# A change to a kernel

A Trainium2 kernel in raw Bass. Each change is traced through the code before it is run; then its result is given, and at the end why.

## The inputs

From the reference program:

~~~python
kernel_name = 'mk_vit_tower_cls_d1_tok_img768_r4_33856c'
~~~

The reference program's inputs, by name, type and shape:

~~~text
x: float32 [64, 224, 224, 3]
cls_tok: float32 [1, 1, 192]
L0_tok_W: float32 [3840, 192]
L0_tok_b: float32 [192]
L0_attn_ww1: float32 [2304, 192]
L0_attn_ww2: float32 [192, 768]
L0_attn_bb2: float32 [192]
L0_attn_sx1: float32 []
L0_attn_zx1: float32 []
L0_attn_sw1: float32 []
L0_attn_zw1: float32 []
L0_attn_sq: float32 []
L0_attn_zq: float32 []
L0_attn_sk: float32 []
L0_attn_zk: float32 []
L0_attn_sa: float32 []
L0_attn_za: float32 []
L0_attn_sv: float32 []
L0_attn_zv: float32 []
L0_attn_sx2: float32 []
L0_attn_zx2: float32 []
L0_attn_sw2: float32 []
L0_attn_zw2: float32 []
L0_ffn_w_in: float32 [1024, 192]
L0_ffn_g_in: float32 [192]
L0_ffn_w_out: float32 [192, 512]
L0_ffn_g_out: float32 [512]
~~~

## The kernel

This version passes the check below. Parts that the changes do not touch are left out, as marked.

~~~python
import concourse.bass as bass
from concourse import mybir
from contextlib import ExitStack
def vit_tower_kernel(nc, xt, w_tok, tok_b, cls_tok, w1t, w2t, bb2, quant, w_in_t, g_in, w_out_t, g_out,
                     h_res, x_int, z_row, out):
    fp32, bf16, i16, i32 = mybir.dt.float32, mybir.dt.bfloat16, mybir.dt.int16, mybir.dt.int32
    ALU = mybir.AluOpType
    ACT = mybir.ActivationFunctionType
    AX = mybir.AxisListType
    B, N, D = out.shape
    HEADS, DH = 12, 64
    INNER = HEADS * DH
    KH = D // 2
    TOK = [(0, 128), (128, N - 128)]
    R1 = N - 128
# ... lines 16 to 18 left out
    HID = g_out.shape[0]
    PACK = 6
    LN_EPS, RMS_EPS, Q_EPS = 1e-5, 1e-6, 1e-5
    SX1, ZX1, SW1, ZW1, SQ, ZQ, SK, ZK, SA, ZA, SV, ZV, SX2, ZX2, SW2, ZW2 = range(16)
    ctx = ExitStack()
    with ctx:
        def sb(name, shape, dt):
            return ctx.enter_context(nc.sbuf_tensor(name, shape, dt))
        def sem(name):
            return ctx.enter_context(nc.semaphore(name))
        def wait(eng, s, value):
            if isinstance(value, int) and value <= 0:
                return
            eng.wait_ge(s, value)
        def wait_apart(eng, s, value):
            wait(eng, s, value)
            if not isinstance(value, int):
                eng.sem_inc(s_apart[eng.engine], 1)
        psum = ctx.enter_context(nc.psum_tensor("psum", [128, 8, 512], fp32))
        ident = sb("ident", [128, 128], bf16)
# ... lines 39 to 41 left out
        inv = sb("inv", [128, 16], fp32)
        zi = sb("zi", [128, 16], i32)
        zr = sb("zr", [128, 16], fp32)
        lo = sb("lo", [128, 16], fp32)
        hi = sb("hi", [128, 16], fp32)
        prod = sb("prod", [128, 8], fp32)
        fac = sb("fac", [128, 8], fp32)
        F_Q, F_K, F_V, F_EXP, F_O, F_Y = range(6)
        tokb = sb("tokb", [128, D], fp32)
        bb2b = sb("bb2b", [128, D], fp32)
        ginb = sb("ginb", [128, D], fp32)
        goutb = sb("goutb", [128, HID], fp32)
# ... lines 54 to 63 stand in the diff
        wmix = big[:, NR + NF:NR + NF + ND].rearrange("p (a b c) -> p a b c", a=2, b=2)
        xring = big[:, o_x:o_h].rearrange("p (a b) -> p a b", a=PACK)
        hb, hp = [big[:, o_h + k * NH:o_h + (k + 1) * NH].rearrange("p (a b c) -> p a b c", a=2, b=PACK)
# ... lines 67 to 70 left out
        rstd = sb("rstd", [128, PACK], fp32)
        rs = sb("rs", [128, 2, PACK], fp32)
        xi = big[:, o_xi:o_xb].bitcast(i16).rearrange("p (a b) -> p a b", a=PACK)
# ... lines 74 to 90 stand in the diff
        ex = big[:, 0:6 * HN].rearrange("p (i t h n) -> p i t h n", i=3, t=2, h=HEADS)
        zb = big[:, 6 * HN:8 * HN].rearrange("p (i h n) -> p i h n", i=2, h=HEADS)
        o_pt, n_pt = 8 * HN, 2 * HEADS * (N + 1)
        pT = big[:, o_pt:o_pt + n_pt].bitcast(bf16).rearrange("p (i t h n) -> p i t h n", i=2, t=2, h=HEADS)
# ... lines 95 to 97 left out
        sa_hot = sb("sa_hot", [128, 3, 32], fp32)
        pi = sb("pi", [128, 2, HEADS, N + 1], i16)
        oi = sb("oi", [128, 2, 6, N], i16)
        ob = sb("ob", [128, 6, N + 1], bf16)
        att = sb("att", [128, 2, 2, D], fp32)
        s_quant = sem("quant_loaded")
        s_apart = {e: sem(f"waited_{n}") for n, e in enumerate(
# ... lines 105 to 108 left out
        s_stepp = sem("pool_constant_step")
# ... lines 110 to 115 left out
        s_x = [sem(f"x_loaded_{s}") for s in range(PACK)]
# ... lines 117 to 121 left out
        s_rstd = sem("rstd_ready")
        s_rs = sem("rstd_over_s_ready")
        s_xi = sem("x_int16_ready")
# ... lines 125 to 133 stand in the diff
        s_exp = sem("exp_done")
        s_zsum = sem("softmax_summed")
        s_pad = sem("softmax_sum_padded")
        s_zt = sem("softmax_sum_turned")
# ... lines 138 to 142 left out
        s_pb = sem("probs_quantised")
        s_ob = sem("heads_quantised")
        s_added = [sem(f"attention_added_{p}") for p in range(2)]
# ... lines 146 to 174 left out
        def folds():
            for c in range(KC):
                halves = [(2 * c + half) // 3 for half in range(2)]
                parts = [(0, 128)] if c not in MIXED else [(0, 64), (64, 128)]
                for (p0, p1), quadrant in zip(parts, halves):
# ... lines 180 to 190 left out
                    yield both, wraw[p0:p1, c, 0, :], by_none
                    yield w[2], both, by_col
                    yield col, both, by_row
# ... lines 194 to 224 stand in the diff
            return [(-1, 1), (0, 0)], [(B - 1, (B - 1) % 2), (B, B % 2)]
# ... lines 226 to 238 stand in the diff
        st3 = sb("st3", [128, 2, 2, 6], fp32)
        mv3 = sb("mv3", [128, 2, 2, 2], fp32)
        zc = sb("zc", [128, 2, 2, D], fp32)
# ... lines 242 to 244 left out
        xflat = xring[:, :, :].rearrange("p a b -> p (a b)")
        yg = xflat[:, 0:4 * HID].rearrange("p (a b c) -> p a b c", a=2, b=2)
        silu, yy = [xflat[:, 2 * k * HID:2 * (k + 1) * HID].rearrange("p (a b) -> p a b", a=2) for k in (2, 3)]
# ... lines 248 to 254 stand in the diff
        def val(which, par, k, rows, n=None):
            return pt[0:rows, which, par, k, 0:n]
        def pair_of(t):
            def pair(lag):
# ... lines 259 to 271 left out
                step(t, t % 2)
        def pair_rows(dram, j, rows, n):
            return dram[bass.ds(j * 256, rows * n), :].rearrange("(a p) d -> p a d", p=rows)
# ... lines 275 to 281 stand in the diff
            img = dram[half * HB:(half + 1) * HB, :, :]
            if along_x:
                return img[:, bass.ds(t0, 4), :]
            return img[:, t0:t0 + 3 * GRID + 1:GRID, :]
        @block.sync
        def _(sp):
            sp.dma_start(wraw[:, :, :, :], w_tok).then_inc(s_wraw, 16)
            sp.dma_start(sc[:, :], quant.partition_broadcast(128)).then_inc(s_quant, 16)
# ... lines 290 to 295 stand in the diff
                    sp.dma_start(xring[:, s, :], xt[bass.ds(PACK * i + s, 1), :, :]
                                 .rearrange("a p n -> p (a n)")).then_inc(s_x[s], 16)
            load_pack(0)
            with sp.Fori(1, P_IN) as i:
                load_pack(i)
            for i in range(P_IN, LAST):
                load_pack(i)
# ... lines 303 to 316 stand in the diff
                    for g in range(3):
                        sp.dma_start(z_row[g, :, :], zinv[g:128:32, 0:N]).then_inc(s_zrow, 16)
                    wait_apart(sp, s_zrow, 48 * b)
                    wait_apart(sp, s_pi, 2 * b - 4)
                    for g in range(3):
# ... lines 322 to 328 stand in the diff
            def pair_step(t, par):
                if at := pair_of(t)(0):
                    r, n = at
                    wait_apart(sp, s_t["zc"], t - 1)
                    sp.dma_start(tin[0:r, par, 0:n, :], pair_rows(h_att, t, r, n)).then_inc(s_t3[par], 16)
            over_pairs(sp, pair_step)
            for p in range(2):
                sp.wait_ge(s_t3o[p], loads_of(NPAIR - 1 - (NPAIR - 1 - p) % 2, p))
# ... lines 337 to 343 stand in the diff
                act.wait_ge(s_xb, i + 1)
                act.wait_ge(s_hp, i + 1)
                for s in range(PACK):
                    g, half = s // 2, s % 2
# ... lines 348 to 351 left out
            def load_weight(n):
                w = (w1t, w2t, w_in_t, w_out_t)[n]
                wait(act, s_stage_free, n)
# ... lines 355 to 361 left out
            for i in range(PEEL, LAST):
                if (i - PEEL) in (0, 1, 3):
                    load_weight((0, 1, 3).index(i - PEEL) + 1)
                border = [(0, 1, True), (GRID - 1, 1, True), (1, 0, False), (1, GRID - 1, False)]
                store_pack(i, i % 2, *((i + 1, 1, True) if i < P_IN else border[i - P_IN]))
# ... lines 367 to 373 stand in the diff
                act.dma_start(dram[:, 0, :], src[0:B, 0, 2, :]).then_inc(s_st1[0], 16)
            def added(image, par):
# ... lines 376 to 415 stand in the diff
            factor = {}
            for k, name in ((F_Q, "q"), (F_K, "k"), (F_V, "v"), (F_EXP, "exp"), (F_O, "o"), (F_Y, "y")):
                factor[k] = act.alloc_register("factor_" + name)
                act.reg_load(factor[k], fac[0:1, k:k + 1].bitcast(i32))
            def image_step(b, par, tri):
                n = 0
                for u in range(U1):
                    U = U1 * b + u
                    if exists(b, 0):
                        g, t, r = u // 2, u % 2, TOK[u % 2][1]
                        act.wait_ge(s_scores, U + 1)
                        wait(act, s_pi, 2 * b - 5 + t)
                        act.activation(ex[0:r, tri, t, 4 * g:4 * g + 4, :].rearrange("p (a h) n -> p a h n", a=2),
                                       psum[0:r, 2 * t:2 * t + 2, 0:2 * N]
                                       .rearrange("p a (h n) -> p a h n", h=2), ACT.Exp,
                                       scale=factor[F_EXP]).then_inc(s_exp, 1)
# ... lines 432 to 435 left out
            def pair_step(t, par):
                pair, oth = pair_of(t), 1 - par
# ... lines 438 to 449 left out
                if at := pair(3):
                    r, n = at
                    for a in range(n):
                        act.wait_ge(s_t["hid"], 2 * (t - 3) + a + 1)
                        wait(act, s_t["y"], 2 * (t - 4) + a + 1)
                        act.activation(silu[0:r, a, :], psum[0:r, 2 * a + 1, :], ACT.Silu,
                                       scale=pt[0:r, 0, oth, F_, a:a + 1]).then_inc(s_t["silu"], 1)
                if at := pair(4):
# ... lines 458 to 460 left out
                    for a in range(n):
                        ins = act.activation(yi3[0:r, a, :], yg[0:r, par, a, :], ACT.Copy,
                                             scale=pt[0:r, 1, par, S_, a:a + 1])
# ... lines 464 to 502 left out
        def _(pool):
# ... lines 504 to 507 left out
            pool.wait_ge(s_stepp, 4)
            nc.gpsimd.affine_select(out=ident[:, :], in_=ident[:, :], compare_op=ALU.not_equal, fill=1.0,
                                    base=0, pattern=[[-1, 128]], channel_multiplier=1).then_inc(s_stepp, 1)
            pool.wait_ge(s_wraw, 16)
            for count, (dst, one, two) in enumerate(folds()):
                if two is None:
                    pool.wait_ge(s_weff0, 4)
                    nc.gpsimd.tensor_copy(dst, one).then_inc(s_weffe, 1)
                else:
                    nc.gpsimd.tensor_tensor(dst, one, two, ALU.add).then_inc(s_weffe, 1)
# ... lines 518 to 520 left out
            def pack_factors(i, par, k, s0, s1, r):
# ... lines 522 to 530 left out
                if not isinstance(i, int) or i > 1:
                    wait_apart(pool, s_st1[par], 16 * PACK * (i - par))
# ... lines 533 to 537 left out
            with pool.Fori(0, LAST // 2 - 1) as i:
                for par in range(2):
                    pack_factors(2 * i + 2 + par, par, 2 * i + 2 + par, 0, PACK, 128)
# ... lines 541 to 552 stand in the diff
                if at := pair(4):
                    r, n = at
                    wait_apart(pool, s_t["square"], t - 3)
                    wait_apart(pool, s_t["y_factors"], t - 5)
                    g.tensor_scalar(val(1, par, MS, r, n), val(1, par, T_, r, n), 1.0 / HID, RMS_EPS,
                                    ALU.mult, ALU.add).then_inc(s_t["yms"], 1)
# ... lines 559 to 561 left out
                if at := pair(0):
# ... lines 563 to 565 left out
                    g.tensor_scalar(val(0, par, MS, r, n), mv3[0:r, par, 0:n, 1], 1.0 + RMS_EPS,
                                    LN_EPS * RMS_EPS, ALU.mult, ALU.add).then_inc(s_t["vareps"], 1)
# ... lines 568 to 570 left out
                if at := pair(3):
                    r, n = at
                    for a in range(n):
                        pool.wait_ge(s_t["y"], 2 * (t - 3) + a + 1)
                        if a == 0:
                            wait(pool, s_t["yi"], t - 4)
# ... lines 577 to 580 left out
        def _(dve):
            v = nc.vector
            dve.wait_ge(s_wraw, 16)
            for k in range(1, 5):
                v.tensor_tensor(weff[:, 0, :, :], wraw[:, :, 0, :] if k == 1 else weff[:, 0, :, :],
                                wraw[:, :, k, :], ALU.add).then_inc(s_weff0, 1)
# ... lines 587 to 589 left out
            def const(ins):
                ins.then_inc(s_step, 1)
                n[0] += 1
                dve.wait_ge(s_step, n[0])
# ... lines 594 to 607 left out
            const(v.tensor_tensor(col(fac, F_O), col(prod, 2), col(inv, SX2), ALU.mult))
            const(v.tensor_tensor(col(fac, F_Y), col(sc, SX2), col(sc, SW2), ALU.mult))
            dve.wait_ge(s_bias, 80)
# ... lines 611 to 617 stand in the diff
            const(v.memset(sa_hot[:, :, :], 0.0))
            for g in range(3):
                const(v.tensor_copy(sa_hot[:, g, g:g + 1], col(sc, SA)))
            def clip(dst, src, s, r, which):
                return v.tensor_scalar(dst, src, lo[0:r, which:which + 1], hi[0:r, which:which + 1],
                                       ALU.max, ALU.min)
            def slot_stats(k, s, par, r, tile=None):
                if tile is None:
                    v.tensor_copy(hb[0:r, par, s, :], clsb[0:r, :]).then_inc(s_h, 1)
                else:
                    dve.wait_ge(s_emb, tile + 1)
                    v.tensor_tensor(hb[0:r, par, s, :], psum[0:r, s, 0:D], tokb[0:r, :], ALU.add).then_inc(s_h, 1)
                dve.wait_ge(s_h, k + 1)
                v.bn_stats(st[0:r, s, :], hb[0:r, par, s, :]).then_inc(s_st, 1)
            def quantise(i, par, k, s0, s1, r):
                dve.wait_ge(s_rs, k + 1)
                for s in range(s0, s1):
                    ins = v.tensor_scalar(xi[0:r, s, :], hb[0:r, par, s, :], mv[0:r, par, s, 0:1],
                                          rs[0:r, par, s:s + 1], ALU.subtract, ALU.mult)
                ins.then_inc(s_xi, 1)
# ... lines 638 to 644 stand in the diff
                for s in range(PACK):
                    slot_stats(PACK * i + s, s, par, 128, PACK * i + s)
                wait_apart(dve, s_st, PACK * (i + 1))
# ... lines 648 to 657 left out
            def quantise_weight(n, rows, cols, dst, scale, low, high):
                v.tensor_scalar(stage_i[0:rows, 0:cols], stage[0:rows, 0:cols], scale, None, ALU.mult)\
                    .then_inc(s_stage_free, 1)
                dve.wait_ge(s_stage_free, n + 1)
                v.tensor_scalar(dst, stage_i[0:rows, 0:cols], low, high, ALU.max, ALU.min).then_inc(s_wq, 1)
# ... lines 663 to 665 left out
            def ternary_weight(n, k, rows, cols, dst):
# ... lines 667 to 672 left out
                quantise_weight(n, rows, cols, dst, wsc[0:rows, k:k + 1], -1.0, 1.0)
            for n_w, i in enumerate(range(PEEL, LAST)):
                pack_step(i, i % 2)
# ... lines 676 to 683 stand in the diff
                elif n_w == 2:
                    ternary_sum(0, KH, 4 * HID)
                elif n_w == 3:
# ... lines 687 to 695 left out
            v.bn_aggr(mv[0:B, 0, 2, :], st[0:B, 2, :]).then_inc(s_mv, 1)
# ... lines 697 to 703 left out
            v.memset(psum[:, 4, N:NZ], 1.0).then_inc(s_pad, 1)
            quantise(LAST, 0, LAST, 2, 3, B)
            quantise(LAST, 0, LAST + 1, 0, 2, 128)
            def image_step(b, par, tri):
                nxt = 1 - par
                def clip_probs(image, ip, t):
                    r = TOK[t][1]
                    dve.wait_ge(s_pi, 2 * image + t + 1)
                    wait(dve, full["o"], 3 * (image - 1))
                    clip(pT[0:r, ip, t, :, 0:N], pi[0:r, t, :, 0:N], None, r, ZA).then_inc(s_pb, 1)
                def normalise(image, ip, it, t):
                    r = TOK[t][1]
                    dve.wait_ge(s_zb, 48 * (image + 1))
                    dve.wait_ge(s_exp, U1 * (image + 1))
                    wait(dve, s_pb, 2 * image + t - 1)
# ... lines 719 to 735 stand in the diff
                    dve.wait_ge(s_zt, b)
                    wait(dve, s_zinv, b - 1)
                    v.reciprocal(zti[:, :, 0:3], zt[:, :, 0:3]).then_inc(s_zti, 1)
# ... lines 739 to 757 stand in the diff
                x = "xy"[which]
                step, done = s_t[x + "_step"], s_t[x + "_factors"]
                V = lambda k: val(which, par, k, r, n)
                if phase == 0:
                    dve.wait_ge(s_t[x + "_rms"], j + 1)
                    wait(dve, s_t["y_amax" if which else "amax"], j + 1)
# ... lines 764 to 775 left out
            def pair_step(t, par):
                pair, oth = pair_of(t), 1 - par
# ... lines 778 to 783 left out
                def centre(a):
                    if (at := pair(0)) and a < at[1]:
                        r, n = at
                        if a == 0:
                            dve.wait_ge(s_t["mean_var"], t + 1)
                            wait(dve, s_t["xi"], t - 1)
                        ins = v.scalar_tensor_tensor(zc[0:r, par, a, :], tin[0:r, par, a, :],
# ... lines 791 to 839 left out
                if at := pair(5):
# ... lines 841 to 845 left out
                    for a in range(n):
                        ins = v.scalar_tensor_tensor(oo[0:r, oth, a, :], psum[0:r, 6, a * D:(a + 1) * D],
# ... lines 848 to 864 left out
        def _(pe):
            mm = nc.tensor.matmul
            def tile(s, cls, p0, r):
                for c in range(KC):
                    last = mm(psum[p0:p0 + r, s, 0:D], xring[:, s, c * 128 + p0:c * 128 + p0 + r],
                              weight_of(cls, c), start=(c == 0), stop=(c == KC - 1))
                return last
            def pack(i, cls):
                for s in range(PACK):
                    pe.wait_ge(s_x[s], 16 * (i + 1))
                    wait(pe, s_h, PACK * (i - 1) + s + 1)
# ... lines 876 to 880 left out
            for n, cls in enumerate([TOP, BOTTOM, LEFT, RIGHT]):
                pe.wait_ge(s_weffe, FOLDS)
                pack(P_IN + n, cls)
                if n % 2 == 1:
                    k = n // 2
                    rows = KH if k == 0 else 128
# ... lines 887 to 889 left out
            for s, pair in enumerate(CORNERS):
                pe.wait_ge(s_x[s], 16 * N_PACKS)
                pe.wait_ge(s_h, PACK * (LAST - 1) + s + 1)
                for side, cls in enumerate(pair):
                    last = tile(s, cls, side * B, B)
                last.then_inc(s_emb, 1)
# ... lines 896 to 987 stand in the diff
                    r, n = at
                    pe.wait_ge(s_t["xT_read"], t - 2)
                    for a in range(n):
                        wait(pe, s_t["y"], 2 * (t - 4) + a + 1)
                        for half in (1, 0):
                            for c in range(2):
                                last = mm(psum[0:r, 2 * a + half, :], zT3[:, oth, a, c, 0:r],
                                          winb[:, c, half * HID:(half + 1) * HID],
                                          start=(c == 0), stop=(c == 1))
                        last.then_inc(s_t["hid"], 1)
                if at := pair(2):
                    r, n = at
                    pe.wait_ge(s_t["xb"], t - 1)
                    wait(pe, s_t["xT_read"], t - 2)
                    dst = psum[0:KH, 4, :].bitcast(bf16)[:, 0:512].rearrange("p (a c n) -> p a c n", a=2, c=2)
                    for a in range(n):
                        for c in range(2):
                            last = nc.tensor.transpose(dst[:, a, c, 0:r], zb3[0:r, a, c * KH:(c + 1) * KH],
                                                       ident[0:r, 0:r])
                    last.then_inc(s_t["xT_summed"], 1)
                if at := pair(5):
                    r, n = at
                    pe.wait_ge(s_t["yb"], t - 4)
                    wait(pe, s_t["yT_read"], t - 5)
                    dst = psum[:, 5, :].bitcast(bf16).rearrange("p (a c n) -> p a c n", a=2, c=4)
                    for a in range(n):
                        for c in range(4):
                            last = nc.tensor.transpose(dst[:, a, c, 0:r], yb3[0:r, a, c * 128:(c + 1) * 128],
                                                       ident[0:r, 0:r])
                    last.then_inc(s_t["yT_summed"], 1)
                if at := pair(5):
                    r, n = at
                    pe.wait_ge(s_t["yT_read"], t - 4)
                    wait(pe, s_t["o_ready"], t - 5)
                    for a in range(n):
                        for c in range(4):
                            last = mm(psum[0:r, 6, a * D:(a + 1) * D], yT3[:, a, c, 0:r], woutb[:, c, :],
                                      start=(c == 0), stop=(c == 3))
                    last.then_inc(s_t["o_summed"], 1)
            over_pairs(pe, pair_step)
def kernel(**inputs):
# ... lines 1029 to 1032 left out
    B, IMG, _, C = x.shape
    P, G = 16, 14
    D = inputs["L0_tok_W"].shape[1]
# ... lines 1036 to 1043 left out
    xt = np.concatenate(tiles).reshape(98, 128, 6, 128).transpose(0, 3, 2, 1).reshape(98, 128, 768)
    w = np.asarray(inputs["L0_tok_W"]).reshape(2, P // 2, 2, P // 2, 5, C, D).transpose(0, 2, 1, 3, 5, 4, 6)
    w = w.reshape(6, 128, 5, D).transpose(1, 0, 2, 3)
# ... lines 1047 to 1056 stand in the diff
        "w_out_t": halves(np.asarray(inputs["L0_ffn_w_out"]), 128), "g_out": inputs["L0_ffn_g_out"],
    }
    arrays = {k: np.ascontiguousarray(a) for k, a in arrays.items()}
    nc = bacc.Bacc("TRN2", target_bir_lowering=False, num_devices=1)
    aps = [nc.dram_tensor(k, a.shape, mybir.dt.from_np(a.dtype), kind="ExternalInput").ap()
# ... lines 1062 to 1068 stand in the diff
    r = run_bass_kernel_spmd(nc, [arrays], core_ids=[0])
    return r.results[0]["out"]
~~~

## The check

Each version is built for the chip and then run in the instruction-level simulator with its race detector on. The run must end, and the outputs must be finite and agree with the reference within bounds. A version can fail by a data race, a semaphore race, a deadlock, NaN or inf, wrong values, a read of memory that it has not written, or a refusal by the build. The simulator fills memory that was never written with NaN and refuses most reads of bytes that still belong to an earlier tile. The race detector takes semaphore waits and drains, with what follows from them, as order. Queue order serves between TensorE's matmuls and transposes, except in the row-tile case below; on another engine it does not order a compute instruction's write after an earlier compute instruction's read, whatever the distance. It also counts as data races, when nothing orders them, two engines on one PSUM bank and 32-partition quadrant, reads included; two matmuls from different row tiles of one tiling mode into one bank and quadrant; and two Pool instructions in which different Q7 cores both read or both write the same 16 partitions, the cores being counted from each operand's start partition. A wait on an engine's compute instruction covers its earlier compute instructions. Most reads of SBUF or PSUM bytes last written under another tensor's name are refused, padding included.

## Change 1, to the kernel above

~~~diff
--- before.py
+++ after.py
@@ -54,10 +54,10 @@
         clsb = sb("clsb", [B, D], fp32)
         NR, NF, ND = KC * 5 * D, 4 * KC * D, 4 * D
         NX, NH = PACK * KC * 128, 2 * PACK * D
-        NI = PACK * D // 2
+        NI, XW = PACK * D // 2, 256
         o_x, o_h = NR + NF + ND, NR + NF + ND + NX
         o_xi, o_xb = o_h + 2 * NH, o_h + 2 * NH + NI
-        o_st = o_xb + NH // 2
+        o_st = o_xb + PACK * XW
         big = sb("big", [128, o_st + 3 * INNER], fp32)
         wraw = big[:, 0:NR].rearrange("p (a b c) -> p a b c", a=KC, b=5)
         weff = big[:, NR:NR + NF].rearrange("p (a b c) -> p a b c", a=4, b=KC)
@@ -74,17 +74,17 @@
         xb = big[:, o_xb:o_st].bitcast(bf16).rearrange("p (a b c) -> p a b c", a=2, b=PACK)
         stage = big[:, 0:NR]
         stage_i = big[:, o_st:o_st + 3 * INNER].bitcast(i16)
-        w1b = sb("w1b", [KH, 2, 3 * INNER], bf16)
+        w1b = sb("w1b", [128, 2, 3 * INNER], bf16)
         w2b = sb("w2b", [128, KC, D], bf16)
         winb = sb("winb", [KH, 2, 2 * HID], bf16)
         woutb = sb("woutb", [128, 4, D], bf16)
         wsum = sb("wsum", [128, 2], fp32)
         wdeq = sb("wdeq", [128, 2], fp32)
         wsc = sb("wsc", [128, 2], fp32)
-        xq = sb("xq", [128, 2, 2, D], bf16)
-        xT = sb("xT", [KH, 2, N], bf16)
-        qki = sb("qki", [128, 12, N], i16)
-        qkb = sb("qkb", [128, 2, 12, N + 1], bf16)
+        NT16 = (N + 15) // 16 * 16
+        xT = sb("xT", [128, 2, 2, 2, NT16], bf16)
+        qki = sb("qki", [128, 6, 2, N], i16)
+        qkb = sb("qkb", [128, 2, 12, 2, N + 1], bf16)
         vi = sb("vi", [128, 2, 2, INNER], i16)
         vb = sb("vb", [128, 3, 2, INNER], bf16)
         HN, NZ = HEADS * N, 224
@@ -125,9 +125,10 @@
         s_xb = sem("x_quantised")
         s_hp = sem("h_plus_bias_ready")
         s_st1 = [sem(f"stage1_stored_{p}") for p in range(2)]
-        s_xq = [sem(f"xq_loaded_{p}") for p in range(2)]
-        full = {k: sem(f"{k}_summed") for k in ("xt", "qk", "v", "o", "y")}
-        evac = {k: sem(f"{k}_read") for k in ("xt", "qk", "v", "o", "y")}
+        s_xpad = sem("x_rows_padded")
+        s_xT = [sem(f"xT_loaded_{p}") for p in range(2)]
+        full = {k: sem(f"{k}_summed") for k in ("qk", "v", "o", "y")}
+        evac = {k: sem(f"{k}_read") for k in ("qk", "v", "o", "y")}
         s_qkb = sem("qk_quantised")
         s_vb = sem("v_quantised")
         s_scores = sem("scores_summed")
@@ -194,31 +195,27 @@
                     for dst, src in same:
                         yield dst, src, None
         FOLDS = len(list(folds()))
-        SLOTS = [[("v", 3, 0), ("xt", 0, 1)],
-                 [("o", 0, -3), ("qk", 0, 1), ("qk", 1, 1)],
-                 [("o", 1, -3), ("qk", 2, 1), ("qk", 3, 1)],
-                 [("o", 2, -3), ("qk", 4, 1), ("qk", 5, 1)],
-                 [("v", 0, 1), ("v", 1, 1)],
-                 [("v", 2, 1), ("y", 0, -3), ("y", 1, -3)]]
+        SLOTS = [[("qk", 0, 2), ("qk", 1, 2)],
+                 [("qk", 2, 2), ("qk", 3, 2), ("o", 0, -3)],
+                 [("qk", 4, 2), ("qk", 5, 2)],
+                 [("v", 0, 1), ("v", 1, 1), ("o", 1, -3)],
+                 [("v", 2, 1), ("v", 3, 1)],
+                 [("y", 0, -4), ("o", 2, -3)]]
+        def pair_base(b):
+            return b - b % 2 + 2
         PIECES = [p for slot in SLOTS for p in slot]
-        PER = {"xt": 1, "qk": 6, "v": 4, "o": 3, "y": 2}
+        FIRST = [sum(len(slot) for slot in SLOTS[:u]) for u in range(6)]
+        PER = {"qk": 6, "v": 4, "o": 3, "y": 1}
         NP = len(PIECES)
         def exists(b, d):
-            return not isinstance(b, int) or 0 <= b + d < B
-        def nth(kind, k, image):
-            return PER[kind] * image + k + 1
-        def bank_of(n):
-            return 5 + (n % 3 if n < NP - 1 else 1)
+            return 0 <= b + d < B
+        def bank_of(b, n):
+            return 5 + (NP * (b + 2) + n) % 3
         def before(b, n):
-            back, m = 0, n - 1
-            while back < 3:
-                if m < 0:
-                    back, m = back + 1, m + NP
-                bb = b - back
-                kind, k, d = PIECES[m]
-                if bank_of(m) == bank_of(n) and exists(bb, d) and not (isinstance(bb, int) and bb < -1):
-                    return kind, nth(kind, k, bb + d)
-                m -= 1
+            for m in range(NP * b + n - 1, -3 * NP, -1):
+                kind, k, d = PIECES[m % NP]
+                if bank_of(m // NP, m % NP) == bank_of(b, n) and exists(m // NP, d):
+                    return kind, PER[kind] * (m // NP + d) + k + 1
             return None
         ORD = [0, 2, 1, 3]
         def images():
@@ -226,13 +223,14 @@
         U1 = 6
         def has_unit(b, u):
             d = u // U1
-            return exists(b, d) and not (isinstance(b, int) and b + d < 0)
+            return exists(b, d)
         NT = B * N // 128
         RT = B * N - NT * 128
         NPAIR = NT // 2 + 1
         LAGS = 7
         UNROLL = 4
         h_att = h_res.rearrange("b n d -> (b n) d")
+        x_rows = x_int[0:B * N, :].rearrange("(b n) d -> b n d", b=B)
         out = out.rearrange("b n d -> (b n) d")
         tin = sb("tin", [128, 2, 2, D], fp32)
         tres = sb("tres", [128, 2, 2, D], fp32)
@@ -248,7 +246,7 @@
         ysq = sb("ysq", [128, HID], bf16)
         yi3 = sb("yi3", [128, 2, HID], i16)
         yb3 = sb("yb3", [128, 2, HID], bf16)
-        yT3 = sb("yT3", [128, 2, 4, 128], bf16)
+        yT3 = xflat[:, 8 * HID:8 * HID + 512].bitcast(bf16).rearrange("p (a c n) -> p a c n", a=2, c=4)
         oo = sb("oo", [128, 2, 2, D], fp32)
         pt = sb("pt", [128, 2, 2, 8, 2], fp32)
         MS, RMS, MAX, T_, A127, INV, S_, F_ = range(8)
@@ -275,7 +273,7 @@
         def loads_of(j, par):
             return 16 * ((j - par) // 2 + 1) if isinstance(j, int) else 8 * (j - par) + 16
         def over_images(eng, step):
-            for b in range(-1, B + 3):
+            for b in range(-2, B + 4):
                 step(b, b % 2, b % 3)
         def dst_rows(dram, y, x, half, along_x):
             t0 = 1 + y * GRID + x
@@ -290,6 +288,8 @@
             for dst, src in ((tokb, tok_b), (bb2b, bb2), (ginb, g_in), (goutb, g_out)):
                 sp.dma_start(dst[:, :], src.partition_broadcast(128)).then_inc(s_bias, 16)
             sp.dma_start(clsb[:, :], cls_tok.partition_broadcast(B)).then_inc(s_bias, 16)
+            sp.wait_ge(s_stepp, 4)
+            sp.dma_start(x_int[B * N:B * N + 16, :], vi[0:16, 0, 0, 0:XW].bitcast(bf16)).then_inc(s_xpad, 16)
             def load_pack(i, last=False):
                 for s in range(2 if last else PACK):
                     wait_apart(sp, s_emb, PACK * i + s - PACK + 1)
@@ -303,14 +303,14 @@
             load_pack(LAST, last=True)
             for p in range(2):
                 sp.wait_ge(s_st1[p], STORED[p])
-            def load_xq(image, par):
-                for t, (t0, r) in enumerate(TOK):
-                    sp.dma_start(xq[0:r, par, t, :], x_int[bass.ds(image, 1), t0:t0 + r, :]
-                                 .rearrange("a n d -> (a n) d")).then_inc(s_xq[par], 16)
+            sp.wait_ge(s_xpad, 16)
+            def load_xT(image):
+                sp.dma_start_transpose(xT[:, image // 2 % 2, :, image % 2, :], x_int[image * N:image * N + NT16, :])\
+                  .then_inc(s_xT[image % 2], 16)
             def image_step(b, par, tri):
-                if exists(b, 2):
-                    wait_apart(sp, full["xt"], b + 1)
-                    load_xq(b + 2, par)
+                if exists(b, 4):
+                    wait_apart(sp, full["v"], 4 * (b + 1))
+                    load_xT(b + 4)
                 if has_unit(b, -U1):
                     wait_apart(sp, s_zinv, b)
                     wait_apart(sp, s_zb, 48 * (b - 1))
@@ -322,7 +322,8 @@
                         sp.dma_start(zb[:, 1 - par, 4 * g:4 * g + 4, :].rearrange("p h n -> p (h n)"),
                                      z_row[g, :, :].rearrange("h n -> (h n)").partition_broadcast(128))\
                           .then_inc(s_zb, 16)
-            load_xq(0, 0)
+            for image in range(2):
+                load_xT(image)
             over_images(sp, image_step)
             for p in range(2):
                 sp.wait_ge(s_added[p], 32 * (B // 2))
@@ -337,7 +338,7 @@
         @block.scalar
         def _(act):
             def store(par, y, x, half, s, along_x):
-                for src, dram in ((hp, h_res), (xb, x_int)):
+                for src, dram in ((hp, h_res), (xb, x_rows)):
                     act.dma_start(dst_rows(dram, y, x, half, along_x),
                                   src[:, par, s, :]).then_inc(s_st1[par], 16)
             def store_pack(i, par, y, x, along_x):
@@ -367,7 +368,7 @@
             act.wait_ge(s_xb, LAST + 2)
             act.wait_ge(s_hp, LAST + 2)
             corners = [(0, 0), (0, GRID - 1), (GRID - 1, 0), (GRID - 1, GRID - 1)]
-            for src, dram in ((xb, x_int), (hp, h_res)):
+            for src, dram in ((xb, x_rows), (hp, h_res)):
                 for c, (y, x) in enumerate(corners):
                     p0 = (c % 2) * B
                     act.dma_start(dram[:, 1 + y * GRID + x, :], src[p0:p0 + B, 0, c // 2, :]).then_inc(s_st1[0], 16)
@@ -376,40 +377,34 @@
                 return 32 * ((image - par) // 2) if isinstance(image, int) else 16 * (image - par)
             def read_piece(b, par, n):
                 kind, k, d = PIECES[n]
-                if not exists(b, d) or (isinstance(b, int) and b + d < 0):
+                if not exists(b, d):
                     return
-                im, bank = b + d, bank_of(n)
-                act.wait_ge(full[kind], nth(kind, k, im))
-                if kind == "xt":
-                    wait(act, full["v"], 4 * im)
-                    src = psum[0:KH, bank, :].bitcast(bf16)[:, 0:2 * (N + 1)]\
-                        .rearrange("p (c n) -> p c n", c=2)[:, :, 0:N]
-                    act.activation(xT[:, :, :], src, ACT.Copy).then_inc(evac[kind], 1)
-                elif kind == "qk":
-                    if k in (0, 3):
-                        wait(act, s_qkb, 2 * im - 1 + k // 3)
-                    act.activation(qki[:, 2 * k:2 * k + 2, :], psum[:, bank, 0:2 * N]
+                im, bank = b + d, bank_of(b, n)
+                ip = im % 2
+                act.wait_ge(full[kind], PER[kind] * im + k + 1)
+                if kind == "qk":
+                    if k == 0:
+                        wait(act, s_qkb, b + 2)
+                    act.activation(qki[:, k, :, :], psum[:, bank, 0:2 * N]
                                    .rearrange("p (c n) -> p c n", c=2), ACT.Copy,
-                                   scale=factor[F_Q if k < 3 else F_K])\
+                                   scale=factor[(F_Q, F_K)[b % 2]])\
                        .then_inc(evac[kind], 1)
                 elif kind == "v":
                     t, half = k // 2, k % 2
                     r, W = TOK[t][1], INNER // 2
                     if k == 0:
                         wait(act, s_vb, im - 1)
-                    act.activation(vi[0:r, par if d == 0 else 1 - par, t, half * W:(half + 1) * W], psum[0:r, bank, 0:W], ACT.Copy,
+                    act.activation(vi[0:r, ip, t, half * W:(half + 1) * W], psum[0:r, bank, 0:W], ACT.Copy,
                                    scale=factor[F_V]).then_inc(evac[kind], 1)
                 elif kind == "y":
-                    r = TOK[k][1]
-                    ip = par if d % 2 == 0 else 1 - par
-                    if not isinstance(im, int) or im > 1:
+                    if im > 1:
                         wait(act, s_added[ip], added(im, ip))
-                    act.activation(att[0:r, ip, k, :], psum[0:r, bank, 0:D], ACT.Copy,
-                                   scale=factor[F_Y]).then_inc(evac[kind], 1)
+                    act.activation(att[:, ip, :, :], psum[:, bank, 0:2 * D].rearrange("p (t d) -> p t d", t=2),
+                                   ACT.Copy, scale=factor[F_Y]).then_inc(evac[kind], 1)
                 else:
                     if k == 0:
                         wait(act, s_ob, im - 1)
-                    act.activation(oi[:, par if d % 2 == 0 else 1 - par, 2 * k:2 * k + 2, :], psum[:, bank, 0:2 * N]
+                    act.activation(oi[:, ip, 2 * k:2 * k + 2, :], psum[:, bank, 0:2 * N]
                                    .rearrange("p (c n) -> p c n", c=2), ACT.Copy,
                                    scale=factor[F_O]).then_inc(evac[kind], 1)
             act.wait_ge(s_step, CONST_STEPS)
@@ -541,12 +536,11 @@
             pack_factors(LAST, 0, LAST, 2, 3, B)
             pack_factors(LAST, 0, LAST + 1, 0, 2, 128)
             def image_step(b, par, tri):
-                if has_unit(b, -3 * U1):
-                    nxt = 1 - par
+                if has_unit(b, -4 * U1):
+                    wait_apart(pool, evac["y"], b - 3)
                     for t, (t0, r) in enumerate(TOK):
-                        wait_apart(pool, evac["y"], 2 * b - 5 + t)
-                        pool.dma_start(h_res[bass.ds(b - 3, 1), t0:t0 + r, :].rearrange("a n d -> (a n) d"),
-                                       att[0:r, nxt, t, :], accum_op=ALU.add).then_inc(s_added[nxt], 16)
+                        pool.dma_start(h_res[bass.ds(b - 4, 1), t0:t0 + r, :].rearrange("a n d -> (a n) d"),
+                                       att[0:r, par, t, :], accum_op=ALU.add).then_inc(s_added[par], 16)
             over_images(pool, image_step)
             def pair_step(t, par):
                 pair, oth, g = pair_of(t), 1 - par, nc.gpsimd
@@ -611,7 +605,7 @@
             dve.wait_ge(s_stepp, 5)
             const(v.memset(fac[:, 6:8], 0.0))
             const(v.memset(prod[:, 3:8], 0.0))
-            const(v.memset(qkb[:, :, :, N:N + 1], 0.0))
+            const(v.memset(qkb[:, :, :, :, N:N + 1], 0.0))
             const(v.memset(ob[:, :, N:N + 1], 0.0))
             const(v.memset(pt[...], 0.0))
             const(v.memset(zti[:, :, :], 0.0))
@@ -638,7 +632,8 @@
                 dve.wait_ge(s_xi, k + 1)
                 if not isinstance(i, int) or i > 1:
                     wait(dve, s_st1[par], 16 * PACK * (i - par))
-                clip(xb[0:r, par, s0:s1, :], xi[0:r, s0:s1, :], None, r, ZX1).then_inc(s_xb, 1)
+                clip(xb[0:r, par, s0:s1, 0:D], xi[0:r, s0:s1, :], None, r, ZX1)
+                clip(xb[0:r, par, s0:s1, D:XW], xi[0:r, s0:s1, 128:D], None, r, ZX1).then_inc(s_xb, 1)
             def pack_step(i, par):
                 if not isinstance(i, int) or i > 1:
                     dve.wait_ge(s_hp, i - 1)
@@ -676,8 +671,8 @@
                 if n_w in (0, 1, 2, 4):
                     dve.wait_ge(s_stage_in, 16 * ((0, 1, 2, 4).index(n_w) + 1))
                 if n_w == 0:
-                    quantise_weight(0, KH, 6 * INNER, w1b[:, :, :].rearrange("p c n -> p (c n)"),
-                                    inv[0:KH, SW1:SW1 + 1], lo[0:KH, ZW1:ZW1 + 1], hi[0:KH, ZW1:ZW1 + 1])
+                    quantise_weight(0, 128, 6 * INNER, w1b[:, :, :].rearrange("p c n -> p (c n)"),
+                                    inv[:, SW1:SW1 + 1], lo[:, ZW1:ZW1 + 1], hi[:, ZW1:ZW1 + 1])
                 elif n_w == 1:
                     quantise_weight(1, 128, KC * D, w2b[:, :, :].rearrange("p c n -> p (c n)"),
                                     inv[:, SW2:SW2 + 1], lo[:, ZW2:ZW2 + 1], hi[:, ZW2:ZW2 + 1])
@@ -719,17 +714,18 @@
                     v.tensor_tensor(pi[0:r, t, :, 0:N], ex[0:r, it, t, :, :], zb[0:r, ip, :, :],
                                     ALU.mult).then_inc(s_pi, 1)
                 def clip_qk(half):
-                    dve.wait_ge(evac["qk"], 6 * (b + 1) + 3 * (half + 1))
-                    wait(dve, s_scores, 6 * b)
-                    clip(qkb[:, nxt, 6 * half:6 * half + 6, 0:N], qki[:, 6 * half:6 * half + 6, :], None,
+                    e = pair_base(b)
+                    dve.wait_ge(evac["qk"], 6 * (b + 3))
+                    wait(dve, s_scores, U1 * (e - 2))
+                    clip(qkb[:, e // 2 % 2, 6 * half:6 * half + 6, :, 0:N].rearrange("p c i n -> p (c i) n"),
+                         qki[:, :, :, :].rearrange("p c i n -> p (c i) n"), None,
                          128, (ZQ, ZK)[half]).then_inc(s_qkb, 1)
+                if has_unit(b, -3 * U1):
+                    clip_probs(b - 3, nxt, 1)
                 if has_unit(b, -U1):
                     dve.wait_ge(evac["v"], 4 * b)
                     wait(dve, full["o"], 3 * (b - 3))
                     clip(vb[:, (tri + 2) % 3, :, :], vi[:, nxt, :, :], None, 128, ZV).then_inc(s_vb, 1)
-                if has_unit(b, -3 * U1):
-                    clip_probs(b - 3, nxt, 1)
-                if has_unit(b, -U1):
                     dve.wait_ge(s_zsum, b)
                     wait(dve, s_zti, b - 1)
                     v.transpose(zt[:, :, :].rearrange("p a b -> p (a b)"), psum[:, 4, 0:NZ]).then_inc(s_zt, 1)
@@ -739,19 +735,16 @@
                     dve.wait_ge(s_zti, b)
                     wait(dve, s_zrow, 48 * (b - 1))
                     v.transpose(zinv[:, :], zti[:, :, :].rearrange("p a b -> p (a b)")).then_inc(s_zinv, 1)
+                if has_unit(b, -4 * U1):
+                    dve.wait_ge(evac["o"], 3 * b - 9)
+                    wait(dve, full["y"], b - 4)
+                    clip(ob[:, :, 0:N], oi[:, par, :, :], None, 128, ZX2).then_inc(s_ob, 1)
                 if has_unit(b, -2 * U1):
                     normalise(b - 2, par, (tri + 1) % 3, 0)
-                if exists(b, 1):
-                    clip_qk(0)
+                if exists(b, 2):
+                    clip_qk(b % 2)
                 if has_unit(b, -2 * U1):
                     clip_probs(b - 2, par, 0)
-                if exists(b, 1):
-                    clip_qk(1)
-                if has_unit(b, -3 * U1):
-                    dve.wait_ge(evac["o"], 3 * b - 6)
-                    wait(dve, full["y"], 2 * b - 6)
-                    clip(ob[:, :, 0:N], oi[:, nxt, :, :], None, 128, ZX2).then_inc(s_ob, 1)
-                if has_unit(b, -2 * U1):
                     normalise(b - 2, par, (tri + 1) % 3, 1)
             over_images(dve, image_step)
             def factor(phase, which, j, par, r, n):
@@ -896,92 +889,97 @@
             pe.wait_ge(s_h, PACK * LAST + 3)
             pe.wait_ge(s_wq, 4)
             pe.wait_ge(s_pad, 1)
-            def product(b, par, tri, n):
+            def part(b, kind, k):
+                if kind == "qk":
+                    ch = (6 * (b % 2) + k) * 128
+                    return slice(0, 128), 2 * N, w1b[:, :, ch:ch + 128], xT[:, pair_base(b) // 2 % 2, :, :, 0:N]
+                (t0, r), W, im = TOK[k // 2], INNER // 2, b + 1
+                c0 = 2 * INNER + k % 2 * W
+                return slice(0, r), W, xT[:, im // 2 % 2, :, im % 2, t0:t0 + r], w1b[:, :, c0:c0 + W]
+            def projections(b, u):
+                kind, k, d = SLOTS[u][0]
+                if not exists(b, d):
+                    return
+                pair = [(bank_of(b, FIRST[u] + i), *part(b, kind, k + i)) for i in range(2)]
+                for im in (pair_base(b), pair_base(b) + 1) if kind == "qk" else (b + 1,):
+                    pe.wait_ge(s_xT[im % 2], 16 * (im // 2 + 1))
+                for i, (bank, rows, n, left, right) in enumerate(pair):
+                    if prior := before(b, FIRST[u] + i):
+                        wait(pe, evac[prior[0]], prior[1])
+                    mm(psum[rows, bank, 0:n], left[:, 0], right[:, 0], start=True, stop=False)
+                for i, (bank, rows, n, left, right) in enumerate(pair):
+                    half = slice(i * DH, (i + 1) * DH)
+                    last = mm(psum[rows, bank, 0:n], left[half, 1], right[half, 1], start=False, stop=True)
+                last.then_inc(full[kind], 2)
+            def out_projection(b, n):
                 kind, k, d = PIECES[n]
-                if not exists(b, d) or (isinstance(b, int) and b + d < 0):
+                if not exists(b, d):
                     return
-                im, bank = b + d, bank_of(n)
-                ip = par if d % 2 == 0 else 1 - par
+                im, bank = b + d, bank_of(b, n)
                 if prior := before(b, n):
                     wait(pe, evac[prior[0]], prior[1])
-                if kind == "xt":
-                    pe.wait_ge(s_xq[ip], xq_count(im, ip))
-                    dst = psum[0:KH, bank, :].bitcast(bf16)[:, 0:2 * (N + 1)]\
-                        .rearrange("p (c n) -> p c n", c=2)
-                    for c in range(2):
-                        for t, (t0, r) in enumerate(TOK):
-                            last = nc.tensor.transpose(dst[:, c, t0:t0 + r],
-                                                       xq[0:r, ip, t, c * KH:(c + 1) * KH], ident[0:r, 0:r])
-                elif kind == "qk":
-                    if k == 0:
-                        pe.wait_ge(evac["xt"], im + 1)
-                    for j in range(2):
-                        ch = (2 * k + j) * 128
-                        for c in range(2):
-                            last = mm(psum[:, bank, j * N:(j + 1) * N], w1b[:, c, ch:ch + 128], xT[:, c, :],
-                                      start=(c == 0), stop=(c == 1))
-                elif kind == "v":
-                    t, half = k // 2, k % 2
-                    t0, r = TOK[t]
-                    W = INNER // 2
-                    for c in range(2):
-                        last = mm(psum[0:r, bank, 0:W], xT[:, c, t0:t0 + r],
-                                  w1b[:, c, 2 * INNER + half * W:2 * INNER + (half + 1) * W],
-                                  start=(c == 0), stop=(c == 1))
-                elif kind == "o":
-                    it = (tri + d) % 3
-                    pe.wait_ge(s_pb, 2 * im + 2)
-                    pe.wait_ge(s_vb, im + 1)
-                    for c in range(2):
-                        for t, r in ((0, 128), (1, R1)):
-                            for i in range(2):
-                                head, j = 4 * k + 2 * c + i, 4 * k + ORD.index(2 * c + i)
-                                last = mm(psum[i * DH:(i + 1) * DH, bank, c * N:(c + 1) * N],
-                                          vb[0:r, it, t, head * DH:(head + 1) * DH], pT[0:r, ip, t, j, 0:N],
-                                          start=(t == 0), stop=(t == 1))
-                else:
-                    pe.wait_ge(s_ob, im + 1)
-                    t0, r = TOK[k]
+                pe.wait_ge(s_ob, im + 1)
+                for t, (t0, r) in enumerate(TOK):
                     for c in range(6):
-                        last = mm(psum[0:r, bank, 0:D], ob[:, c, t0:t0 + r], w2b[:, c, :],
+                        last = mm(psum[0:r, bank, t * D:(t + 1) * D], ob[:, c, t0:t0 + r], w2b[:, c, :],
                                   start=(c == 0), stop=(c == 5))
                 last.then_inc(full[kind], 1)
-            def xq_count(image, par):
-                return 32 * ((image - par) // 2 + 1) if isinstance(image, int) else 16 * (image - par) + 32
+            def weighted_values(b, tri, n):
+                kind, k, d = PIECES[n]
+                if not exists(b, d):
+                    return
+                im, bank = b + d, bank_of(b, n)
+                if prior := before(b, n):
+                    wait(pe, evac[prior[0]], prior[1])
+                pe.wait_ge(s_pb, 2 * im + 2)
+                pe.wait_ge(s_vb, im + 1)
+                for c in range(2):
+                    for t, r in ((0, 128), (1, R1)):
+                        for i in range(2):
+                            head, j = 4 * k + 2 * c + i, 4 * k + ORD.index(2 * c + i)
+                            last = mm(psum[i * DH:(i + 1) * DH, bank, c * N:(c + 1) * N],
+                                      vb[0:r, (tri + d) % 3, t, head * DH:(head + 1) * DH],
+                                      pT[0:r, im % 2, t, j, 0:N], start=(t == 0), stop=(t == 1))
+                last.then_inc(full[kind], 1)
+            def scores(b, par, u):
+                if exists(b, 1 if u == 5 else 0):
+                    w, im = (u + 1) % U1, b if u < 5 else b + 1
+                    qk = qkb[:, im // 2 % 2, :, im % 2, :]
+                    t0, r = TOK[w % 2]
+                    if u == 5:
+                        pe.wait_ge(s_qkb, pair_base(b - 1) + 2)
+                    wait(pe, s_exp, U1 * b + u)
+                    for i in range(4):
+                        head, po = 4 * (w // 2) + i, (i % 2) * DH
+                        c = head // 2
+                        last = mm(psum[0:r, 2 * (w % 2) + i % 2, (i // 2) * N:(i // 2 + 1) * N],
+                                  qk[po:po + DH, 6 + c, t0:t0 + r], qk[po:po + DH, c, 0:N],
+                                  start=True, stop=True)
+                    last.then_inc(s_scores, 1)
+            def sums(b, tri, u):
+                for w in ((u - 2) % U1, (u - 1) % U1) if has_unit(b, u - 1) else ():
+                    image, it, t, r = ((b, tri) if u else (b - 1, (tri + 2) % 3)) + (w % 2, TOK[w % 2][1])
+                    pe.wait_ge(s_exp, U1 * image + w + 1)
+                    if w == 0:
+                        wait(pe, s_zt, image)
+                    for j in range(4):
+                        last = mm(psum[32 * j:32 * j + 32, 4, 0:N], sa_hot[0:r, w // 2, :],
+                                  ex[0:r, it, t, 4 * (w // 2) + j, :], start=(w == 0), stop=(w == 5))
+                    if w == 5:
+                        last.then_inc(s_zsum, 1)
             def image_step(b, par, tri):
-                n = 0
                 for u in range(U1):
-                    U = U1 * b + u
-                    product(b, par, tri, n)
-                    n += 1
-                    if exists(b, 1 if u == 5 else 0):
-                        w, ip = (u + 1) % U1, par if u < 5 else 1 - par
-                        t0, r = TOK[w % 2]
-                        if u == 5:
-                            pe.wait_ge(s_qkb, 2 * b + 4)
-                        wait(pe, s_exp, U)
-                        for i in range(4):
-                            head, po = 4 * (w // 2) + i, (i % 2) * DH
-                            c = head // 2
-                            last = mm(psum[0:r, 2 * (w % 2) + i % 2, (i // 2) * N:(i // 2 + 1) * N],
-                                      qkb[po:po + DH, ip, 6 + c, t0:t0 + r], qkb[po:po + DH, ip, c, 0:N],
-                                      start=True, stop=True)
-                        last.then_inc(s_scores, 1)
-                    for w in ((u - 2) % U1, (u - 1) % U1) if u % 2 == 0 and has_unit(b, u - 1) else ():
-                        image, it, t, r = ((b, tri) if u else (b - 1, (tri + 2) % 3)) + (w % 2, TOK[w % 2][1])
-                        pe.wait_ge(s_exp, U1 * image + w + 1)
-                        if w == 0:
-                            wait(pe, s_zt, image)
-                        for j in range(4):
-                            last = mm(psum[32 * j:32 * j + 32, 4, 0:N], sa_hot[0:r, w // 2, :],
-                                      ex[0:r, it, t, 4 * (w // 2) + j, :], start=(w == 0), stop=(w == 5))
-                        if w == 5:
-                            last.then_inc(s_zsum, 1)
-                    for _ in SLOTS[u][1:]:
-                        product(b, par, tri, n)
-                        n += 1
+                    if u < 5:
+                        projections(b, u)
+                    else:
+                        out_projection(b, FIRST[u])
+                    scores(b, par, u)
+                    if u % 2 == 0:
+                        sums(b, tri, u)
+                    else:
+                        weighted_values(b, tri, FIRST[u + 1] - 1 if u < 5 else NP - 1)
             over_images(pe, image_step)
-            pe.wait_ge(evac["y"], 2 * B)
+            pe.wait_ge(evac["y"], B)
             def pair_step(t, par):
                 pair, oth = pair_of(t), 1 - par
                 if at := pair(3):
@@ -1047,10 +1045,12 @@
     def halves(a, p):
         n, k = a.shape
         return a.T.reshape(k // p, p, n).transpose(1, 0, 2).reshape(p, k // p * n)
+    w1 = np.asarray(inputs["L0_attn_ww1"]).T
+    w1t = np.concatenate([w1[0:128], np.concatenate([w1[128:192], w1[128:192]])], axis=1)
     names = ["sx1", "zx1", "sw1", "zw1", "sq", "zq", "sk", "zk", "sa", "za", "sv", "zv", "sx2", "zx2", "sw2", "zw2"]
     arrays = {
         "xt": xt, "w_tok": w, "tok_b": inputs["L0_tok_b"], "cls_tok": np.asarray(inputs["cls_tok"]).reshape(D),
-        "w1t": halves(np.asarray(inputs["L0_attn_ww1"]), 96), "w2t": halves(np.asarray(inputs["L0_attn_ww2"]), 128),
+        "w1t": w1t, "w2t": halves(np.asarray(inputs["L0_attn_ww2"]), 128),
         "bb2": inputs["L0_attn_bb2"],
         "quant": np.stack([np.asarray(inputs["L0_attn_" + n]).reshape(()) for n in names]),
         "w_in_t": halves(np.asarray(inputs["L0_ffn_w_in"]), 96), "g_in": inputs["L0_ffn_g_in"],
@@ -1062,7 +1062,7 @@
            for k, a in arrays.items()]
     N = G * G + 1
     h_res = nc.dram_tensor("h_res", (B, N, D), mybir.dt.float32, kind="Internal").ap()
-    x_int = nc.dram_tensor("x_int", (B, N, D), mybir.dt.bfloat16, kind="Internal").ap()
+    x_int = nc.dram_tensor("x_int", (B * N + 16, 256), mybir.dt.bfloat16, kind="Internal").ap()
     z_row = nc.dram_tensor("z_row", (3, 4, N), mybir.dt.float32, kind="Internal").ap()
     out = nc.dram_tensor("out", (B, N, D), mybir.dt.float32, kind="ExternalOutput").ap()
     vit_tower_kernel(nc, *aps, h_res, x_int, z_row, out)
~~~

### Trace

1. Hunks in order.
- `XW = 256`; `xb` rows grow from D to XW, so `o_st` and `big` move.
- `w1b` uses 128 partitions. `xq` goes. `xT` is now [128, 2, 2, 2, NT16], `qki` [128, 6, 2, N], and `qkb` holds two pairs.
- Semaphores: `s_xpad` and `s_xT[2]` are new; `s_xq` and the `xt` kinds go.
- `SLOTS`, `bank_of`, `before` and `PER` are new, with lag +2 for qk and -4 for y.
- `x_rows` is a view of `x_int`, which is now (B*N+16, 256).
- `yT3` moves into `xflat`.
- `over_images` runs -2..B+3.
- SP pads `x_int` and issues DMA transposes through `load_xT`.
- Act: `read_piece`, with y in one activation. Pool: accumulation four steps late.
- DVE: two clips into `xb`, and a reordered image step.
- PE: projections in pairs, split by row tile. Host: `w1t` layout.

2. Sizes. D=192, INNER=768, N=197, B=98*128/196=64, NT16=208. `big` holds 22464+2304=24768 words, 99072 bytes. The changed buffers net -1536+2540+9504-2048+1536 = +9996 bytes. The visible tensors sum to roughly 209000 bytes against about 208 KiB, but several allocations are in left-out lines, so an exact total cannot be formed. Nothing printed exceeds the limit.

3. Does the wide `xb` fit? PACK*256 words make 2*PACK*256 bf16, matching a=2, b=PACK, c=256. The second clip copies features 128:192 into columns 192:256. Only that clip increments `s_xb`, and a wait on it covers the first. `dst_rows` yields 256-wide rows for `x_rows`, so store shapes match and the store count is unchanged.

4. Is every transposed row written? Image 63 reads rows 12411..12618. Rows from 12608 on come from the pad DMA out of `vi`, after `s_stepp` reaches 4. The memsets behind that count are left out; the DVE clip of `vi` already reads rows above R1, which needs them initialised. `sp.wait_ge(s_xpad, 16)` orders the pad before `load_xT`. The transpose is 2-byte, issued from SP, into SBUF, with 208 a multiple of 16. One stream issues all of them, so the two-stream corruption does not arise.

5. Contraction: block 0 uses all 128 partitions. Block 1 has features 128:192 in both halves of `xT` and of `w1b`, built by the host concatenate. Piece i uses half i, so each feature is counted once. The two row tiles write different banks. `start=True` comes first in each bank, then `start=False` over the same region.

6. Banks. NP=14, FIRST=[0,2,5,7,10,12]. PE issues pieces 0,1 | 2,3,4 | 5,6 | 7,8,9 | 10,11 | 12,13, in list order; `FIRST[u+1]-1` gives 4 and 9, then 13. A bank comes back after three pieces, and `before` names the last existing one with its evacuation count. `full[kind]` rises by 2 after both pieces, which meets both Act waits.

7. The q/k pipeline. At b=-2 Q of pair 0 is made, at b=-1 K; `s_qkb` goes 1, 2. Scores at b=-1, u=5 wait for 2. At b=1, image 2 waits for 4, after the clips of b=0 and 1. `qki` is reused after `s_qkb` reaches b+2. `qkb` slot e//2%2 is rewritten after U1*(e-2) scores, which covers pair e-4. At b=0 that value is 0, and at b=62 no clip exists. These waits point backwards and form no cycle.

8. Other lags. DVE at b clips `ob` for image b-4: evac o 3b-9 was reached at step b-1, and full y b-4 likewise. PE then waits `s_ob` = b-3, met. `clip_probs(b-3, nxt, 1)` brings `s_pb` to 2b-4, the count the o product needs. Pool waits evac y b-3 and reads `att[par]`, image b-4; the last step is b=67, image 63.

9. y reads all 128 partitions of 384 columns, while t=1 writes only 69. The remaining bytes were written by earlier 394-column qk products in the same bank. `first_mm` clears bits and not data, as the Trainium skill's PSUM page says, so the values are finite; the DMA takes only 0:r.

10. `yT3` occupies xflat 4096:4608, exactly to its end and past `yy`. It overlaps `zb` inside `big`, but pair steps start on PE after `evac["y"]` reaches B, which follows every use of `zb`. Closed.

11. `xT` overwrites. Loading image b+4 waits `full["v"]` 4*(b+1), the v product of image b. The qk products of image b were issued earlier on PE in either parity. The buffer itself is protected.

12. Does each `s_xT` wait have one possible set of increments? SP first runs `for image in range(2): load_xT(image)`. At b=-2, `exists(b, 4)` holds and the wait value is 4*(-1) = -4, so `wait` returns at once and `load_xT(2)` is issued. At b=-1 the value is 0, so `load_xT(3)` follows without a wait. The z block needs image b-1, so it does not run. Images 0 and 2 are now both in flight on `s_xT[0]`, and images 1 and 3 on `s_xT[1]`.

13. PE at b=-2 waits `s_xT[0]` and `s_xT[1]` at 16*(0//2+1) = 16. The skill's DMA page says that the increment arrives as up to 16 separate +1 writes, that completion is not FIFO per issuing engine, and that two in-flight DMAs on one semaphore can fill each other's count. So 16 can be reached with part of image 0 missing.

14. Does the steady state close it? Middle trip b=10: SP waits full v 44, reached at PE step 9, then issues image 14 on `s_xT[0]`. The previous load there, image 12, is first awaited by PE at step 10, u=0, so it may still be in flight. The wait for 16*7 on it can be met by increments of image 14. The removed code differed: `load_xq(2, 0)` waited `full["xt"]` 1, which implies that image 0's load had been awaited. Nothing printed supplies that order here.

15. Weighing. Arithmetic, banks, lags and overlaps hold as far as printed. The fault is in `s_xT[image % 2]`: four buffers with up to two loads outstanding per semaphore. It is met at PE's first projection, independent of timing, since no wait separates the loads. It would also leave the `xT` read unordered, but the ambiguous wait is the root. The forecast is a semaphore race; the remaining doubt is whether the detector takes same-queue transposes as ordered.

Verdict before the run: it fails with a semaphore race (chance of passing: 22 in 100).

### Result

The version failed with a semaphore race.

~~~text
SemaphoreRace: PE (I-9815) waits for semaphore $133 xT_loaded_0 >= 16, which can be met by SP (I-193) (incremented it to 16) and also by SP (I-195) (incremented it to 32): on hardware the wait may pass after either.
~~~

## Trying a fix

Steps 12 to 14 found it. PE (I-9815) waits for xT_loaded_0 >= 16; SP (I-193) is the load of image 0 and SP (I-195) likely that of image 2. Each of the four `xT` slots needs its own semaphore, which keeps the early loads in flight.

~~~diff
--- before.py
+++ after.py
@@ -127,5 +127,5 @@
         s_st1 = [sem(f"stage1_stored_{p}") for p in range(2)]
         s_xpad = sem("x_rows_padded")
-        s_xT = [sem(f"xT_loaded_{p}") for p in range(2)]
+        s_xT = [sem(f"xT_loaded_{p}") for p in range(4)]
         full = {k: sem(f"{k}_summed") for k in ("qk", "v", "o", "y")}
         evac = {k: sem(f"{k}_read") for k in ("qk", "v", "o", "y")}
@@ -307,5 +307,5 @@
             def load_xT(image):
                 sp.dma_start_transpose(xT[:, image // 2 % 2, :, image % 2, :], x_int[image * N:image * N + NT16, :])\
-                  .then_inc(s_xT[image % 2], 16)
+                  .then_inc(s_xT[image % 4], 16)
             def image_step(b, par, tri):
                 if exists(b, 4):
@@ -903,5 +903,5 @@
                 pair = [(bank_of(b, FIRST[u] + i), *part(b, kind, k + i)) for i in range(2)]
                 for im in (pair_base(b), pair_base(b) + 1) if kind == "qk" else (b + 1,):
-                    pe.wait_ge(s_xT[im % 2], 16 * (im // 2 + 1))
+                    pe.wait_ge(s_xT[im % 4], 16 * (im // 4 + 1))
                 for i, (bank, rows, n, left, right) in enumerate(pair):
                     if prior := before(b, FIRST[u] + i):
~~~

Images 0 to 3 now count on separate semaphores. The load of image b+4 follows `full["v"]` at 4*(b+1), and PE issued that v product after its last wait for image b, so one load is outstanding per semaphore and 16*(im//4+1) has one meaning. Two more semaphores still leave fewer than before change 1. The risk is a fault behind this one: values, the unseen memset of `vi`, or a PSUM race. Chance of passing: 77 in 100.

The patched version passed the check.

The run confirms that the four-semaphore version passes; it was not run on a chip. The patch cures the fault: each `xT` slot counts alone, with no new wait and no overlap lost. It costs two semaphores, and the forecast's "still leave fewer than before change 1" is false: the printed declarations concerned number 12 before the change, 11 after it and 13 patched. No other printed place needs mending.

## Why change 1 failed

The Trainium skill's DMA page decides it: a DMA's 16 arrives as separate engine completions, and two DMAs in flight on one semaphore can fill each other's count. The values on a chip could be wrong, since PE may read part of image 0 before it lands; the page records such stale reads on trn2, but this kernel was not run there.

Before the change, `load_xq` waited for `full["xt"]` at b+1, and the transpose behind that count had awaited the previous load of that parity.

The trace in hindsight. The forecast was right, and by the real cause. Steps 12 and 13 decided it: the dropped wait at -4, then PE's wait for 16 with images 0 and 2 both outstanding. Step 14's middle trip recounts correctly (44, image 14, 16*7).

Step 2 is false in "The visible tensors sum to roughly 209000 bytes": with HID=512 the printed allocations add up to 202360 bytes. Its growth of 9996 bytes is right.

Step 4 rested on the left-out memset of `vi`. The result settles step 15's doubt: for this wait the detector does not take the increments of the two transposes on one queue as ordered. The patched version keeps the layout, banks and lags of steps 3 to 11, and the check found no fault in them.

To carry over. When a change issues DMA loads further ahead, count how many can be outstanding on each completion semaphore, including the first trips where a helper drops waits of zero or less. Where a wait counts only the earlier loads on a semaphore, each later load on it must be ordered after that wait, or after the increments that the wait counts. Loads that are awaited together, by a wait for their total, need no order among themselves.
